# A change to a kernel

A Trainium2 kernel in raw Bass. Each change is traced through the code before it is run; then its result is given, and at the end why.

## The inputs

From the reference program:

~~~python
kernel_name = 'mk_seq_preln_d1_jaxref_r8_752ed8'
~~~

The reference program's inputs, by name, type and shape:

~~~text
L0_attn_x: float32 [8, 512, 128]
L0_attn_W_spec: float32 [128, 128]
L0_attn_W_decay: float32 [128, 64]
L0_attn_b_decay: float32 [64]
L0_attn_freqs: float32 [64]
L0_attn_W_out: float32 [128, 128]
L0_ffn_w_q: float32 [128, 2048]
L0_ffn_bn_gamma: float32 [2048]
L0_ffn_bn_beta: float32 [2048]
L0_ffn_keys: float32 [8, 32, 2, 128]
L0_ffn_down_embed: float32 [1024, 128]
L0_ffn_up_embed: float32 [1024, 128]
~~~

## The kernel

This version passes the check below. Parts that the changes do not touch are left out, as marked.

~~~python
from contextlib import ExitStack
import math
import concourse.bass as bass
from concourse import mybir
ALU = mybir.AluOpType
ACT = mybir.ActivationFunctionType
AX = mybir.AxisListType
F32 = mybir.dt.float32
F16 = mybir.dt.float16
BF16 = mybir.dt.bfloat16
U32 = mybir.dt.uint32
P = 128
D = 128
SEQ = 512
GROUPS = 8
TILES = SEQ // P
NTOK = GROUPS * SEQ
F = 64
H = 8
KD = 128
NK = 32
TOP = 8
HF = 2 * H
BROWS = 64 + HF
LO = 8
CH = TILES * H
COLS = SEQ // 2
EPS = 1e-5
ROUND = 1.5 * 2.0 ** 23
COARSE = 1.5 * 2.0 ** 10
WSCALE = 2.0 ** 14
RC, CC = 8, 2
RS, CS = P // RC, 2 * LO // CC
MID = (LO - 1) / 2.0
PAIRS = [(a, b) for a in range(TOP) for b in range(TOP) if (a + 1) * (b + 1) <= TOP]
NP = len(PAIRS)
SKIP = [(a + 1) * (b + 1) - 1 for a, b in PAIRS]
PLACE = [sum(TOP - k for k in SKIP[:c]) for c in range(NP + 1)]
AROWS = ((0, 1, 8), (1, 2, 4), (2, 4, 2), (4, 8, 1))
def wait(eng, sem, value):
    if isinstance(value, int) and value <= 0:
        return
    eng.wait_ge(sem, value)
class Chain:
    def __init__(self, eng, sem):
        self.eng, self.sem, self.n = eng, sem, 0
    def done(self, ins):
        ins.then_inc(self.sem, 1)
        self.n += 1
        return self.n
    def wait(self, n):
        self.eng.wait_ge(self.sem, n)
    def restart(self):
        if self.n:
            self.wait(self.n)
            self.eng.sem_clear(self.sem)
        self.n = 0
def touch(dve, sem, value, cell):
    wait(dve, sem, value)
    dve.memset(cell, 0.0)
def steps(eng, nstages, body):
    first = nstages - 1 + (nstages - 1) % 2
    last = GROUPS - GROUPS % 2
    for s in range(first):
        body(s, s % 2)
    with eng.Fori(first // 2, last // 2) as i:
        for q in range(2):
            body(i * 2 + q, q)
    for s in range(last, GROUPS + nstages - 1):
        body(s, s % 2)
def active(s, lag):
    return not isinstance(s, int) or 0 <= s - lag < GROUPS
def tail(s):
    return isinstance(s, int) and s >= GROUPS
def portions(s):
    return ((0, 1), (1, 2)) if tail(s) else ((0, 2),)
def build(nc, x, w_spec, w_decay, b_decay, freqs, w_out, w_q, bn_gamma, bn_beta, keys, down, up, out):
    with ExitStack() as whole:
        def sb(name, shape, dt=F32, ctx=whole):
            return ctx.enter_context(nc.sbuf_tensor(name, shape, dt))
        def sem(name):
            return whole.enter_context(nc.semaphore(name))
        banks = [whole.enter_context(nc.psum_tensor(f"bank{i}", [P, 512], F32)) for i in range(8)]
# ... lines 84 to 105 left out
        with ExitStack() as ctx:
            def a(name, shape, dt=F32):
                return sb(name, shape, dt, ctx)
# ... lines 109 to 169 left out
            with nc.Block() as block:
# ... lines 171 to 185 left out
                TABLE_STEPS = 13
                LATE, LATE_FIRST = 9, 4
                W_FREQ, W_IN, W_LATE = 16 * 2, 16 * 10, 16 * 6
                @block.gpsimd
                def _(pool):
                    pool.memset(half_pow[:, :], -0.5)
                    pool.memset(eps_row[:, :], EPS)
                    pool.iota(pos_t[:, :], pattern=[[1, SEQ]], base=0, channel_multiplier=0,
                              allow_small_or_imprecise_dtypes=True).then_inc(tables, 1)
                    pool.memset(zeros[:, :], 0.0)
                    pool.memset(ones[:, :], 1.0)
# ... lines 197 to 202 left out
                    def body(s, q):
                        g, g1, g2, r = s, s - 1, s - 2, 1 - q
                        if active(s, 0):
                            wait(pool, aggr1, g + 1)
                            chain.wait(chain.done(pool.tensor_tensor(ve1[:, q, :], mv1[:, q, :, 1], eps_row[:, :], ALU.add)))
                            pool.tensor_tensor(rs1[:, q, :], ve1[:, q, :], half_pow[:, 0:TILES], ALU.pow).then_inc(rstd1, 1)
                        if active(s, 1):
                            wait(pool, rotated, g1 + 1)
                            wait(pool, scanned, g1 - 1)
                            pool.tensor_tensor(pin[:, r, :], rot1[:, r, :], rot2[:, r, :], ALU.add).then_inc(pin_done, 1)
                        if active(s, 1):
                            if isinstance(s, int) and s == 1:
                                pool.wait_ge(sines, 2)
                            wait(pool, scanned, g1 + 1)
                            wait(pool, out_mm, g1 - 1)
                            pool.tensor_tensor(gcos[:, r, :], state[:, r, :], cosT[:, :], ALU.mult).then_inc(rot_out, 1)
                        if active(s, 2):
                            wait(pool, aggr2, g2 + 1)
                            with_eps = chain.done(pool.tensor_tensor(ve2[:, q, :], mv2[:, q, :, 1], eps_row[:, :], ALU.add))
                            pool.tensor_scalar(nm2[:, q, :], mv2[:, q, :, 0], -1.0, None, ALU.mult)
                            chain.wait(with_eps)
                            chain.wait(chain.done(pool.tensor_tensor(rs2[:, q, :], ve2[:, q, :], half_pow[:, 0:TILES], ALU.pow)))
                            pool.tensor_tensor(sh2[:, q, :], nm2[:, q, :], rs2[:, q, :], ALU.mult).then_inc(rstd2, 1)
                        chain.restart()
                    chain = Chain(pool, pool_chain)
                    steps(pool, 3, body)
                @block.scalar
                def _(act):
                    for dst, src, to in ((freq[0:F, :], freqs.rearrange("(f a) -> f a", a=1), f_in),
# ... lines 232 to 235 left out
                        act.dma_start(dst, src).then_inc(to, 16)
                    def late_copies(n0, n1):
                        for n in range(n0, n1):
                            act.wait_ge(late_mm, n + 1)
# ... lines 240 to 247 left out
                            else:
                                dst, src = gbT[:, :], bank[:, 0:2 * HF]
                            act.copy(dst, src).then_inc(late_ev, 1)
                    def body(s, q):
                        g, g1, g2, g3, r = s, s - 1, s - 2, s - 3, 1 - q
                        if isinstance(s, int) and s == 1:
                            act.wait_ge(table_step, TABLE_STEPS)
                            act.activation(cosT[:, :], ph[:, 1, :], ACT.Sin, scale=6.2831850).then_inc(sines, 1)
                            act.activation(sinT[:, :], ph[:, 2, :], ACT.Sin, scale=sgn[:, 0:1]).then_inc(sines, 1)
                            act.wait_ge(w_in, W_IN)
                        if active(s, 1):
# ... lines 259 to 261 left out
                        if active(s, 3):
                            wait(act, xn2_psum, g3 + 1)
                            act.copy(xn2T_all[:, bass.ds(g3 * SEQ, SEQ)], tp2[:, :]).then_inc(xn2T_done, 1)
                        if active(s, 0):
                            wait(act, xn1_psum, g + 1)
                            act.copy(xn1T[:, q, :], tp1[:, :]).then_inc(xn1T_done, 1)
                        if isinstance(s, int) and s == GROUPS:
                            late_copies(0, LATE_FIRST)
# ... lines 270 to 279 left out
                def _(dve):
                    done = [0]
                    def then(ins):
                        ins.then_inc(table_step, 1)
                        done[0] += 1
                        dve.wait_ge(table_step, done[0])
                    dve.memset(half_off[0:64, :], MID)
                    dve.memset(half_off[64:P, :], MID + LO)
# ... lines 288 to 307 left out
                    def times_sines(g1, r):
                        wait(dve, out_mm, g1 - 1)
                        wait(dve, scanned, g1 + 1)
                        dve.tensor_tensor(gsin[:, r, :], state[:, r, :], sinT[:, :], ALU.mult).then_inc(rot_out2, 1)
                    def body(s, q):
                        g, g1, g2, r = s, s - 1, s - 2, 1 - q
                        def tile(group, c):
                            return x_sb[:, bass.ds(group * SEQ + c * P, P)]
                        if active(s, 0):
# ... lines 317 to 320 left out
                            for c in range(TILES):
                                ins = dve.bn_stats(st1[:, q, c, :], tile(g, c))
                            chain.wait(chain.done(ins))
                            for c in range(TILES):
                                ins = dve.bn_aggr(mv1[:, q, c, :], st1[:, q, c, :])
# ... lines 326 to 328 left out
                        if active(s, 1):
                            wait(dve, spec_mm, g1 + 1)
                            wait(dve, pin_done, g1 - 1)
                            dve.tensor_tensor(rot1[:, r, :], spec_u[:, :], cosT[:, :], ALU.mult)
                            dve.tensor_tensor(rot2[:, r, :], spec_s[:, :], sinT[:, :], ALU.mult).then_inc(rotated, 1)
                        if active(s, 0):
                            wait(dve, rstd1, g + 1)
# ... lines 336 to 342 left out
                        if active(s, 1):
# ... lines 344 to 346 left out
                            dve.tensor_tensor_scan(out=state[:, r, :], data0=decay[:, r, :], data1=pin[:, r, :],
                                                   initial=0.0, op0=ALU.mult, op1=ALU.add).then_inc(scanned, 1)
                        last = isinstance(s, int) and s >= GROUPS
                        if active(s, 1) and last:
                            times_sines(g1, r)
                        if active(s, 2):
                            wait(dve, out_mm, g2 + 1)
                            dve.tensor_tensor(x_sb[:, bass.ds(g2 * SEQ, SEQ)], out_p[:, :],
                                              x_sb[:, bass.ds(g2 * SEQ, SEQ)], ALU.add).then_inc(x1_done, 1)
                            touch(dve, x1_done, g2 + 1, idle[:, 2 * TILES + q:2 * TILES + q + 1])
                            for c in range(TILES):
                                ins = dve.bn_stats(st2[:, q, c, :], tile(g2, c))
                            chain.wait(chain.done(ins))
                            for c in range(TILES):
                                ins = dve.bn_aggr(mv2[:, q, c, :], st2[:, q, c, :])
# ... lines 362 to 374 left out
                def _(pe):
                    pe.wait_ge(consts, 2)
                    pe.matmul(gram_p[:, 0:P + 1], zeros[:, 0:P], zeros[:, :], start=True, stop=False)
                    def late_transposes(n0, n1):
                        pe.wait_ge(w_late, W_LATE)
                        for n in range(n0, n1):
# ... lines 381 to 395 left out
                    def norm2_products(g3, r):
                        wait(pe, xn2_done, g3 + 1)
                        for c in range(TILES):
                            pe.matmul(gram_p[:, 0:P + 1], xn2[:, r, c, 0:D], xn2[:, r, c, :], start=False, stop=False)
                        wait(pe, xn2T_done, g3)
                        for c in range(TILES):
                            m = pe.transpose(tp2[:, c * P:(c + 1) * P], xn2[:, r, c, 0:D], ident[:, :])
                        m.then_inc(xn2_psum, 1)
                    def state_product(g2, q):
                        wait(pe, rot_out, g2 + 1)
                        wait(pe, rot_out2, g2 + 1)
                        wait(pe, x1_done, g2)
                        for c in range(TILES):
                            pe.matmul(out_p[:, c * D:(c + 1) * D], gcos[:, q, c * P:(c + 1) * P], wout[:, :], start=True, stop=False)
                            m = pe.matmul(out_p[:, c * D:(c + 1) * D], gsin[:, q, c * P:(c + 1) * P], woutsw[:, :], start=False, stop=True)
                        m.then_inc(out_mm, 1)
                    def body(s, q):
                        g, g1, g2, g3, r = s, s - 1, s - 2, s - 3, 1 - q
                        if active(s, 1):
# ... lines 415 to 418 left out
                            pe.matmul(spec_u[:, :], wspec[:, :], xn1T[:, r, :], start=True, stop=True)
                            pe.matmul(spec_s[:, :], wswap[:, :], xn1T[:, r, :], start=True, stop=True).then_inc(spec_mm, 1)
                            wait(pe, decay_done, g1)
                            pe.matmul(dec_p[:, :], wdec[:, :], xn1T[:, r, :], start=True, stop=True).then_inc(decay_mm, 1)
                        if active(s, 2):
                            state_product(g2, q)
# ... lines 425 to 436 left out
                    steps(pe, 4, body)
                    pe.matmul(gram_p[:, 0:P + 1], zeros[:, 0:P], zeros[:, :], start=False, stop=True).then_inc(gram_done, 1)
            fold_t, fold_rs, fold_m, fold_b1, fold_ev = (sem("fold_t"), sem("fold_rs"), sem("fold_m"), sem("fold_b1"),
                                                         sem("fold_ev"))
            fold = sem("fold")
            blocks = sem("blocks")
            KEEP_BUSY = 8
            PER = 3
            SETS = [(b, range(b * PER, min((b + 1) * PER, HF))) for b in range((HF + PER - 1) // PER)]
            with nc.Block() as block:
                @block.sync
                def _(sp):
                    sp.wait_ge(xn2T_done, GROUPS)
                    for q in range(2):
                        sp.dma_start(xs[:, q, :], xn2T_all[:, q * SEQ:(q + 1) * SEQ]).then_inc(xs_in[q], 16)
                @block.vector
                def _(dve):
                    done = [0]
                    def then(ins):
                        ins.then_inc(fold, 1)
                        done[0] += 1
                        dve.wait_ge(fold, done[0])
                    dve.wait_ge(gram_done, 1)
                    then(dve.tensor_scalar(gram[:, :], gram_p[:, 0:P + 1], 1.0 / NTOK, None, ALU.mult))
# ... lines 461 to 474 left out
                    then(dve.tensor_tensor(normB3, gbT[:, HF:2 * HF].unsqueeze(1).to_broadcast([P, 3, HF]),
                                           stat[:, 6, :].unsqueeze(1).to_broadcast([P, 3, HF]), ALU.subtract))
                    then(dve.tensor_tensor(keysA[:, :, :], keysT[:, :, :], normA[:, :].unsqueeze(2).to_broadcast([P, HF, NK]), ALU.mult))
                    assert done[0] == 10
                    dve.wait_ge(fold_b1, 1)
                    then(dve.tensor_tensor(bias[:, 0, :], banks[6][0:BROWS, :], own_block[:, :], ALU.mult))
                    then(dve.tensor_copy(fold_b[:, :], bias[:, 0, :]))
                    then(dve.tensor_tensor(bias[:, 1, :], bias[:, 0, :], fold_b[:, :], ALU.subtract))
# ... lines 483 to 504 left out
                def _(pe):
                    pe.wait_ge(fold, 1)
                    for b, js in SETS:
                        for k, j in enumerate(js):
                            m = pe.matmul(banks[b][:, k * (P + 1):(k + 1) * (P + 1)], wq_sb[:, j * KD:(j + 1) * KD], gram[:, :],
                                          start=True, stop=True)
                        m.then_inc(fold_t, 1)
                    for n in range(KEEP_BUSY):
                        pe.matmul(banks[7][:, :], ident[:, :], keysT[:, :, :].rearrange("p j k -> p (j k)"), start=True, stop=True)
                    pe.wait_ge(fold, 9)
                    pe.matmul(banks[6][0:BROWS, :], normB[:, :], keysT[:, :, :].rearrange("p j k -> p (j k)"), start=True, stop=True).then_inc(fold_b1, 1)
                    pe.wait_ge(fold, 10)
                    for j in range(HF):
                        m = pe.matmul(banks[5][:, j * NK:(j + 1) * NK], wqT[:, j, :], keysA[:, j, :], start=True, stop=True)
                    m.then_inc(fold_m, 1)
                @block.scalar
                def _(act):
                    act.wait_ge(fold_m, 1)
                    act.copy(fold_M[:, :], banks[5][:, :]).then_inc(fold_ev, 1)
        with ExitStack() as ctx:
            def a(name, shape, dt=F32):
                return sb(name, shape, dt, ctx)
            sim = a("sim", [P, TILES, HF, NK])
            best = a("best", [P, 2, CH, TOP])
            bidx = a("bidx", [P, 2, CH, TOP], U32)
            idx = a("idx", [P, 2, 2, CH, TOP])
            cand = a("cand", [P, CH, NP])
            ecand = a("ecand", [P, CH, NP])
            top = a("top", [P, CH, TOP])
            posu = a("posu", [P, 2, CH, TOP], U32)
            gap = a("gap", [P, 2, CH, TOP])
            ex = a("ex", [P, CH, TOP])
            esum = a("esum", [P, CH])
            einv = a("einv", [P, CH])
            wslot = a("wslot", [P, CH, TOP])
            eslot = a("eslot", [P, CH, TOP])
            took = a("took", [P, PLACE[NP] * CH], F16)
            share = a("share", [P, 3, CH, TOP])
            sl = a("sl", [P, 3, COLS])
            rowid = a("rowid", [P, RC, COLS], F16)
            colid = a("colid", [P, CC, COLS], F16)
            whi = a("whi", [P, COLS], F16)
            wlo = a("wlo", [P, COLS], F16)
            X = a("X", [P, P, COLS], F16)
            Yhi = a("Yhi", [P, 2 * LO, COLS], F16)
            Ylo = a("Ylo", [P, 2 * LO, COLS], F16)
            act_g = a("act_g", [P, LO, SEQ])
            wsb = a("wsb", [P, LO, SEQ])
            simp, gp, wp, slot_p, up_p = banks[0:2], banks[2:4], banks[4:6], banks[6], banks[7]
            out_sent = sem("out_sent")
            sim_mm = [sem(f"sim_mm{c}") for c in range(TILES)]
            sim_ev = [sem(f"sim_ev{c}") for c in range(TILES)]
            g_mm, g_ev, w_mm, w_ev, up_mm = sem("g_mm"), sem("g_ev"), sem("w_mm"), sem("w_ev"), sem("up_mm")
            wg_done, wg_dve = sem("wg_done"), sem("wg_dve")
            axis_top, gap_done, exp_done, w_done = sem("axis_top"), sem("gap_done"), sem("exp_done"), sem("w_done")
            ranked, low_done = sem("ranked"), sem("low_done")
            e_done, slots_mm, slots_ev, idx_done = sem("e_done"), sem("slots_mm"), sem("slots_ev"), sem("idx_done")
            took_done, act_chain, first_numbers = sem("took_done"), sem("act_chain"), sem("first_numbers")
            built, fin = sem("built"), sem("fin")
            ACT_PAIRS = 8
            def taken(c):
                return took[:, PLACE[c] * CH:PLACE[c + 1] * CH].rearrange("p (m k) -> p m k", m=CH)
            def pair_numbers(eng, r, h):
                nh = h.stop - h.start
                k = 0
                for a0, a1, nb in AROWS:
                    n = (a1 - a0) * nb
                    o = ecand[:, h, k:k + n].rearrange("p c (a b) -> p c a b", b=nb)
                    ia = idx[:, r, 0, h, a0:a1].unsqueeze(3).to_broadcast([P, nh, a1 - a0, nb])
                    ib = idx[:, r, 1, h, 0:nb].unsqueeze(2).to_broadcast([P, nh, a1 - a0, nb])
                    eng.tensor_tensor(o, ia, ib, ALU.add)
                    k += n
                for c in range(ACT_PAIRS, NP):
                    ins = eng.tensor_scalar(taken(c)[:, h], posu[:, r, h, SKIP[c]:], float(c), None, ALU.is_equal)
                return ins
            def slot_bank(m0):
                return simp[0] if m0 else slot_p
            TAIL = GROUPS - 2
            DVE_TILES = {TAIL: (0, 1), TAIL + 1: (2, 3)}
            def tail_products(g, c):
                dve_does = c in DVE_TILES[g]
                count = 2 * (g - TAIL) + c % 2 + 1
                return (wg_dve, count) if dve_does else (wg_done, TAIL * TILES + count)
            NB = 8
            TB = COLS // NB
            with nc.Block() as block:
                @block.sync
                def _(sp):
                    def body(s, q):
                        wait(sp, sim_mm[TILES - 1], s - 1)
                        sp.dma_start(xs[:, q, :], xn2T_all[:, bass.ds(s * SEQ, SEQ)]).then_inc(xs_in[q], 16)
                    with sp.Fori(1, GROUPS // 2) as i:
                        for q in range(2):
                            body(i * 2 + q, q)
                    sp.wait_ge(out_sent, 16 * GROUPS)
                @block.tensor
                def _(pe):
                    pe.wait_ge(fold_ev, 2)
                    def model_width(s, g2, tiles):
                        if tiles[0] == 0:
                            wait(pe, fin, g2)
                        for c in tiles:
                            if not tail(s):
                                wait(pe, wg_done, g2 * TILES + c + 1)
                            else:
                                by, count = tail_products(g2, c)
                                pe.wait_ge(by, count)
                            pe.matmul(up_p[:, c * D:(c + 1) * D], ident_w[:, :], x_sb[:, bass.ds(g2 * SEQ + c * P, P)],
                                      start=True, stop=False)
                            for l in range(LO):
                                m = pe.matmul(up_p[:, c * D:(c + 1) * D], wsb[:, l, c * P:(c + 1) * P], up_sb[:, l, :],
                                              start=False, stop=(l == LO - 1))
                        if tiles[-1] == TILES - 1:
                            m.then_inc(up_mm, 1)
                    def body(s, q):
                        g, g1, g2 = s, s - 1, s - 2
                        if active(s, 0):
                            pe.wait_ge(xs_in[q], xs_count(s, q))
                            for c in range(TILES):
                                wait(pe, sim_ev[(c + 2) % TILES], g + 1 if c >= 2 else g)
                                pe.matmul(simp[c % 2][:, :], xs[:, q, c * P:(c + 1) * P], fold_M[:, :], start=True, stop=False)
                                pe.matmul(simp[c % 2][:, :], ones_b[:, :], fold_b[:, :], start=False, stop=True).then_inc(sim_mm[c], 1)
                        for m0, m1 in portions(s):
                            if active(s, 2) and m0 == 0:
                                for l in range(LO):
                                    wait(pe, g_ev, g2 * LO + max(l - 1, 0))
                                    pe.matmul(gp[l % 2][:, :], downT[:, l, :], xn2T_all[:, bass.ds(g2 * SEQ, SEQ)],
                                              start=True, stop=True).then_inc(g_mm, 1)
                            for b in range(m0 * NB // 2, m1 * NB // 2) if active(s, 2) else ():
                                if b == m0 * NB // 2:
                                    wait(pe, built, g2 * 2 + m1)
                                wait(pe, w_ev, g2 * NB + max(b - 1, 0))
                                for t in range(b * TB, (b + 1) * TB):
                                    o = wp[b % 2][:, (t % TB) * 2 * LO:(t % TB + 1) * 2 * LO]
                                    pe.matmul(o, X[:, :, t], Yhi[:, :, t], start=True, stop=False)
                                    m = pe.matmul(o, X[:, :, t], Ylo[:, :, t], start=False, stop=True)
                                m.then_inc(w_mm, 1)
                            if m0:
                                model_width(s, g2, (0, 1))
                            if active(s, 1):
                                wait(pe, e_done, g1 * 2 + m1)
                                wait(pe, w_done, g1 + 1)
                                wait(pe, slots_ev, g1 * 2)
                                if m0:
                                    pe.wait_ge(sim_ev[2], GROUPS)
                                for m2 in range(m0, m1):
                                    for k, src in enumerate((eslot, wslot)):
                                        m = pe.transpose(slot_bank(m0)[:, (2 * k + m2) * P:(2 * k + m2 + 1) * P],
                                                         src[:, 2 * m2 * H:2 * (m2 + 1) * H, :].rearrange("p c k -> p (c k)"), ident[:, :])
                                m.then_inc(slots_mm, m1 - m0)
                        if active(s, 2):
                            model_width(s, g2, (2, 3) if tail(s) else range(TILES))
                    def xs_count(s, q):
                        return (s - q) * 8 + 16
                    steps(pe, 3, body)
                @block.scalar
                def _(act):
                    chain = Chain(act, act_chain)
                    def similarities(g):
                        for c in range(TILES):
                            wait(act, sim_mm[c], g + 1)
                            wait(act, axis_top, g)
                            act.copy(sim[:, c, :, :], simp[c % 2][:, :].rearrange("p (j k) -> p j k", k=NK)).then_inc(sim_ev[c], 1)
                    def body(s, q):
                        g, g1, g2 = s, s - 1, s - 2
                        if active(s, 0) and not (isinstance(s, int) and s == 1):
                            similarities(g)
                        for m0, m1 in portions(s):
                            if active(s, 2) and m0 == 0:
                                if tail(s) and g2 > TAIL:
                                    for c in range(1, TILES, 2):
                                        by, count = tail_products(g2 - 1, c)
                                        act.wait_ge(by, count)
                                else:
                                    wait(act, wg_done, g2 * TILES)
                                for l in range(LO):
                                    wait(act, g_mm, g2 * LO + l + 1)
                                    act.activation(act_g[:, l, :], gp[l % 2][:, :], ACT.Gelu_apprx_tanh).then_inc(g_ev, 1)
                                wait(act, up_mm, g2)
                            for b in range(m0 * NB // 2, m1 * NB // 2) if active(s, 2) else ():
                                wait(act, w_mm, g2 * NB + b + 1)
                                t0 = (b * TB) % P
                                m2 = b * TB // P
                                dst = wsb[:, :, :].rearrange("p l (m r t) -> p m t r l", m=2, r=2)[:, m2, t0:t0 + TB, :, :]
                                act.copy(dst, wp[b % 2][:, :].rearrange("p (t r l) -> p t r l", r=2, l=LO)).then_inc(w_ev, 1)
                            if active(s, 1):
                                n0, n1 = m0 * P, m1 * P
                                bank = slot_bank(m0)
                                E_, W_ = bank[:, n0:n1], bank[:, COLS + n0:COLS + n1]
                                wait(act, slots_mm, g1 * 2 + m1)
                                wait(act, built, g1 * 2)
                                rounded = chain.done(act.activation(sl[:, 0, n0:n1], E_, ACT.Identity, bias=round_up[:, 0:1], scale=1.0 / LO))
                                act.activation(sl[:, 1, n0:n1], E_, ACT.Identity, bias=half_off[:, 0:1])
                                act.copy(whi[:, n0:n1], W_)
                                act.copy(sl[:, 2, n0:n1], W_)
                                chain.wait(rounded)
                                for j in range(RC):
                                    ins = act.activation(rowid[:, j, n0:n1], sl[:, 0, n0:n1], ACT.Identity, bias=unrow[:, j:j + 1])
                                ins.then_inc(slots_ev, m1 - m0)
                        if active(s, 0):
                            wait(act, axis_top, g + 1)
                            wait(act, e_done, g * 2 - 2)
                            act.activation(idx[:, q, 0, :, :], bidx[:, 0, :, :], ACT.Copy, scale=float(NK))
                            act.activation(idx[:, q, 1, :, :], bidx[:, 1, :, :], ACT.Identity, bias=low_off[:, 0:1]).then_inc(idx_done, 1)
                            if isinstance(s, int) and s == 0:
                                similarities(1)
                            wait(act, ranked, g + 1)
                            wait(act, e_done, g * 2)
                            for c in range(ACT_PAIRS):
                                ins = act.activation(taken(c), posu[:, q, :, SKIP[c]:], ACT.Abs, bias=pair_off[:, c:c + 1])
                            chain.wait(chain.done(ins))
                            o = took[:, 0:PLACE[ACT_PAIRS] * CH]
                            act.activation(o, o, ACT.Relu, bias=one[:, 0:1], scale=-1.0).then_inc(took_done, 1)
                            wait(act, gap_done, g + 1)
                            wait(act, w_done, g)
                            act.activation(ex[:, :, :], gap[:, q, :, :], ACT.Exp).then_inc(exp_done, 1)
                        if active(s, 2):
                            wait(act, up_mm, g2 + 1)
                            act.activation(x_sb[:, bass.ds(g2 * SEQ, SEQ)], up_p[:, :], ACT.Copy, scale=1.0 / WSCALE).then_inc(fin, 1)
                            wait(act, fin, g2 + 1)
                            act.dma_start(out[bass.ds(g2, 1)].rearrange("b (c p) d -> p (b c) d", p=P),
                                          x_sb[:, bass.ds(g2 * SEQ, SEQ)].rearrange("p (c d) -> p c d", d=D)).then_inc(out_sent, 16)
                        chain.restart()
                    steps(act, 3, body)
                @block.gpsimd
                def _(pool):
                    def numbers(g1, r, m0, m1):
                        h = slice(m0 * CH // 2, m1 * CH // 2)
                        nh = h.stop - h.start
                        if isinstance(g1, int) and g1 == 0:
                            pool.wait_ge(first_numbers, 1)
                        else:
                            chain.wait(chain.done(pair_numbers(pool, r, h)))
                        wait(pool, slots_mm, g1 * 2)
                        def add(c, shared, added):
                            chain.wait(max(shared, added))
                            return pool.tensor_tensor(eslot[:, h, SKIP[c]:], eslot[:, h, SKIP[c]:], share[:, c % 3, h, SKIP[c]:], ALU.add)
                        before = None
                        for c in range(NP):
                            if c == 0:
                                wait(pool, took_done, g1 + 1)
                            dst = share[:, c % 3, h, SKIP[c]:] if c else eslot[:, h, :]
                            ins = pool.tensor_tensor(dst, taken(c)[:, h], ecand[:, h, c:c + 1].to_broadcast([P, nh, TOP - SKIP[c]]), ALU.mult)
                            shared = chain.done(ins)
                            added = shared if before is None else chain.done(add(c - 1, before, added))
                            before = shared if c else None
                        add(NP - 1, before, added).then_inc(e_done, m1 - m0)
                    def body(s, q):
                        g1, g2, r = s - 1, s - 2, 1 - q
                        if active(s, 1):
                            wait(pool, ranked, g1 + 1)
                            wait(pool, exp_done, g1 - 1)
                            pool.tensor_tensor(gap[:, r, :, :], top[:, :, :], top[:, :, 0:1].to_broadcast([P, CH, TOP]),
                                               ALU.subtract).then_inc(gap_done, 1)
                        if active(s, 2) and not tail(s):
                            wait(pool, slots_ev, g2 * 2 + 2)
                            wait(pool, built, g2 * 2)
                            pool.tensor_tensor(wlo[:, :], sl[:, 2, :], whi[:, :], ALU.subtract).then_inc(low_done, 1)
                        if active(s, 1):
                            wait(pool, idx_done, g1 + 1)
                            for m0, m1 in portions(s):
                                numbers(g1, r, m0, m1)
                            chain.restart()
                        if active(s, 2):
                            wait(pool, g_ev, (g2 + 1) * LO)
                            for c in range(TILES):
                                if tail(s) and c in DVE_TILES[g2]:
                                    continue
                                wait(pool, w_ev, g2 * NB + NB // 2 * (c // 2 + 1))
                                w = wsb[:, :, c * P:(c + 1) * P]
                                pool.tensor_tensor(w, w, act_g[:, :, c * P:(c + 1) * P], ALU.mult).then_inc(wg_done, 1)
                    chain = Chain(pool, pool_chain)
                    steps(pool, 3, body)
                @block.vector
                def _(dve):
                    chain = Chain(dve, dve_chain)
                    def one_hots(g2, m0, m1):
                        n = slice(m0 * P, m1 * P)
                        wait(dve, slots_ev, g2 * 2 + m1)
                        column = chain.done(dve.scalar_tensor_tensor(out=colid[:, 0, n], in0=rowid[:, 0, n], scalar=-float(LO),
                                                                     in1=sl[:, 1, n], op0=ALU.mult, op1=ALU.add))
                        wait(dve, w_mm, g2 * NB - NB // 2 * (2 - m1))
                        if (m0, m1) != (0, 2):
                            dve.tensor_tensor(wlo[:, n], sl[:, 2, n], whi[:, n], ALU.subtract)
                        chain.wait(column)
                        columns = chain.done(dve.tensor_scalar(colid[:, 1, n], colid[:, 0, n], float(CS), None, ALU.subtract))
                        Xc = X[:, :, n].rearrange("p (j i) t -> p i j t", j=RC)
                        for i in range(RS):
                            dve.tensor_scalar(Xc[:, i], rowid[:, :, n], float(i), None, ALU.is_equal)
                        chain.wait(columns)
                        Yc = Ylo[:, :, n].rearrange("p (j i) t -> p i j t", j=CC)
                        for i in range(CS):
                            ins = dve.tensor_scalar(Yc[:, i], colid[:, :, n], float(i), None, ALU.is_equal)
                        chain.wait(chain.done(ins))
                        shape = [P, 2 * LO, (m1 - m0) * P]
                        dve.tensor_tensor(Yhi[:, :, n], Ylo[:, :, n], whi[:, n].unsqueeze(1).to_broadcast(shape), ALU.mult)
                        if (m0, m1) == (0, 2):
                            wait(dve, low_done, g2 + 1)
                        dve.tensor_tensor(Ylo[:, :, n], Ylo[:, :, n], wlo[:, n].unsqueeze(1).to_broadcast(shape),
                                          ALU.mult).then_inc(built, m1 - m0)
                    def softmax(g1):
                        wait(dve, exp_done, g1 + 1)
                        chain.wait(chain.done(dve.tensor_reduce(esum[:, :], ex[:, :, :], AX.X, ALU.add)))
                        chain.wait(chain.done(dve.reciprocal(einv[:, :], esum[:, :])))
                        wait(dve, slots_mm, g1 * 2)
                        dve.scalar_tensor_tensor(out=wslot[:, :, :], in0=ex[:, :, :], scalar=WSCALE,
                                                 in1=einv[:, :].unsqueeze(2).to_broadcast([P, CH, TOP]),
                                                 op0=ALU.mult, op1=ALU.mult).then_inc(w_done, 1)
                    def products(g2):
                        dve.wait_ge(g_ev, (g2 + 1) * LO)
                        dve.wait_ge(w_ev, g2 * NB + NB // 2 * (DVE_TILES[g2][0] // 2 + 1))
                        for c in DVE_TILES[g2]:
                            w = wsb[:, :, c * P:(c + 1) * P]
                            dve.tensor_tensor(w, w, act_g[:, :, c * P:(c + 1) * P], ALU.mult).then_inc(wg_dve, 1)
                    def body(s, q):
                        g, g1, g2, r = s, s - 1, s - 2, 1 - q
                        for m0, m1 in portions(s) if active(s, 2) else ():
                            one_hots(g2, m0, m1)
                            if tail(s) and m0 == 0 and active(s, 1):
                                softmax(g1)
                        early = isinstance(s, int) and s == 1
                        if active(s, 1) and not early and not tail(s):
                            softmax(g1)
                        if early:
                            dve.wait_ge(idx_done, 1)
                            dve.wait_ge(ranked, 1)
                            pair_numbers(dve, r, slice(0, CH)).then_inc(first_numbers, 1)
                        if tail(s):
                            products(g2)
                        if active(s, 0):
                            n = 2 * (TILES + 1)
                            touch(dve, idx_done, g, idle[:, n + q:n + q + 1])
                            touch(dve, e_done, g * 2 - 2, idle[:, n + 2 + q:n + 3 + q])
                            touch(dve, gap_done, g, idle[:, n + 4 + q:n + 5 + q])
                            for c in range(TILES):
                                touch(dve, sim_ev[c], g + 1, idle[:, 2 * c + q:2 * c + q + 1])
                                for j in range(HF):
                                    ins = dve.max(best[:, j // H, c * H + j % H, :], sim[:, c, j, :])
                            top_done = chain.done(ins)
                            if early:
                                softmax(g1)
                            chain.wait(top_done)
                            for c in range(TILES):
                                for j in range(HF):
                                    ins = dve.max_index(bidx[:, j // H, c * H + j % H, :], best[:, j // H, c * H + j % H, :], sim[:, c, j, :])
                            ins.then_inc(axis_top, 1)
                            k = 0
                            for a0, a1, nb in AROWS:
                                n = (a1 - a0) * nb
                                ins = dve.tensor_tensor(cand[:, :, k:k + n].rearrange("p c (a b) -> p c a b", b=nb),
                                                        best[:, 0, :, a0:a1].unsqueeze(3).to_broadcast([P, CH, a1 - a0, nb]),
                                                        best[:, 1, :, 0:nb].unsqueeze(2).to_broadcast([P, CH, a1 - a0, nb]), ALU.add)
                                k += n
                            sums = chain.done(ins)
                            chain.wait(sums)
                            for m in range(CH):
                                ins = dve.max(top[:, m, :], cand[:, m, :])
                            chain.wait(chain.done(ins))
                            for m in range(CH):
                                ins = dve.max_index(posu[:, q, m, :], top[:, m, :], cand[:, m, :])
                            ins.then_inc(ranked, 1)
                        chain.restart()
                    steps(dve, 3, body)
_INS = ['L0_attn_x', 'L0_attn_W_spec', 'L0_attn_W_decay', 'L0_attn_b_decay', 'L0_attn_freqs', 'L0_attn_W_out',
        'L0_ffn_w_q', 'L0_ffn_bn_gamma', 'L0_ffn_bn_beta', 'L0_ffn_keys', 'L0_ffn_down_embed', 'L0_ffn_up_embed']
_OUTS = [((GROUPS, SEQ, D), 'float32')]
def kernel(**inputs):
    import numpy as _np
    import concourse.bacc as _bacc
    from concourse import mybir as _mybir
    from concourse.bass_utils import run_bass_kernel_spmd as _run
    nc = _bacc.Bacc("TRN2", target_bir_lowering=False, num_devices=1)
    arrays, args = {}, []
    for name in _INS:
        v = _np.ascontiguousarray(inputs[name])
        arrays[f"in_{name}_dram"] = v
        args.append(nc.dram_tensor(f"in_{name}_dram", v.shape, _mybir.dt.from_np(v.dtype), kind="ExternalInput").ap())
    for i, (shape, dtype) in enumerate(_OUTS):
        dt = _mybir.dt.from_np(_np.dtype(dtype))
        args.append(nc.dram_tensor(f"out_{i}_dram", shape, dt, kind="ExternalOutput").ap())
# ... lines 885 to 889 left out
~~~

## The check

Each version is built for the chip and then run in the instruction-level simulator with its race detector on. The run must end, and the outputs must be finite and agree with the reference within bounds. A version can fail by a data race, a semaphore race, a deadlock, NaN or inf, wrong values, a read of memory that it has not written, or a refusal by the build. The simulator fills memory that was never written with NaN and refuses most reads of bytes that still belong to an earlier tile.

## Change 1, to the kernel above

~~~diff
--- before.py
+++ after.py
@@ -557,7 +557,7 @@
             g_mm, g_ev, w_mm, w_ev, up_mm = sem("g_mm"), sem("g_ev"), sem("w_mm"), sem("w_ev"), sem("up_mm")
             wg_done, wg_dve = sem("wg_done"), sem("wg_dve")
             axis_top, gap_done, exp_done, w_done = sem("axis_top"), sem("gap_done"), sem("exp_done"), sem("w_done")
-            ranked, low_done = sem("ranked"), sem("low_done")
+            ranked, low_done, inverted = sem("ranked"), sem("low_done"), sem("inverted")
             e_done, slots_mm, slots_ev, idx_done = sem("e_done"), sem("slots_mm"), sem("slots_ev"), sem("idx_done")
             took_done, act_chain, first_numbers = sem("took_done"), sem("act_chain"), sem("first_numbers")
             built, fin = sem("built"), sem("fin")
@@ -577,6 +577,10 @@
                 for c in range(ACT_PAIRS, NP):
                     ins = eng.tensor_scalar(taken(c)[:, h], posu[:, r, h, SKIP[c]:], float(c), None, ALU.is_equal)
                 return ins
+            def weights(eng, g1):
+                wait(eng, slots_mm, g1 * 2)
+                eng.tensor_tensor(wslot[:, :, :], ex[:, :, :], einv[:, :].unsqueeze(2).to_broadcast([P, CH, TOP]),
+                                  ALU.mult).then_inc(w_done, 1)
             def slot_bank(m0):
                 return simp[0] if m0 else slot_p
             TAIL = GROUPS - 2
@@ -695,8 +699,8 @@
                                 wait(act, built, g1 * 2)
                                 rounded = chain.done(act.activation(sl[:, 0, n0:n1], E_, ACT.Identity, bias=round_up[:, 0:1], scale=1.0 / LO))
                                 act.activation(sl[:, 1, n0:n1], E_, ACT.Identity, bias=half_off[:, 0:1])
-                                act.copy(whi[:, n0:n1], W_)
-                                act.copy(sl[:, 2, n0:n1], W_)
+                                act.activation(whi[:, n0:n1], W_, ACT.Copy, scale=WSCALE)
+                                act.activation(sl[:, 2, n0:n1], W_, ACT.Copy, scale=WSCALE)
                                 chain.wait(rounded)
                                 for j in range(RC):
                                     ins = act.activation(rowid[:, j, n0:n1], sl[:, 0, n0:n1], ACT.Identity, bias=unrow[:, j:j + 1])
@@ -764,7 +768,10 @@
                             wait(pool, idx_done, g1 + 1)
                             for m0, m1 in portions(s):
                                 numbers(g1, r, m0, m1)
-                            chain.restart()
+                        if not isinstance(s, int):
+                            wait(pool, inverted, g1)
+                            weights(pool, g1)
+                        chain.restart()
                         if active(s, 2):
                             wait(pool, g_ev, (g2 + 1) * LO)
                             for c in range(TILES):
@@ -802,14 +809,17 @@
                             wait(dve, low_done, g2 + 1)
                         dve.tensor_tensor(Ylo[:, :, n], Ylo[:, :, n], wlo[:, n].unsqueeze(1).to_broadcast(shape),
                                           ALU.mult).then_inc(built, m1 - m0)
-                    def softmax(g1):
+                    def softmax(g1, whole):
                         wait(dve, exp_done, g1 + 1)
-                        chain.wait(chain.done(dve.tensor_reduce(esum[:, :], ex[:, :, :], AX.X, ALU.add)))
-                        chain.wait(chain.done(dve.reciprocal(einv[:, :], esum[:, :])))
-                        wait(dve, slots_mm, g1 * 2)
-                        dve.scalar_tensor_tensor(out=wslot[:, :, :], in0=ex[:, :, :], scalar=WSCALE,
-                                                 in1=einv[:, :].unsqueeze(2).to_broadcast([P, CH, TOP]),
-                                                 op0=ALU.mult, op1=ALU.mult).then_inc(w_done, 1)
+                        summed = chain.done(dve.tensor_reduce(esum[:, :], ex[:, :, :], AX.X, ALU.add))
+                        wait(dve, w_done, g1)
+                        chain.wait(summed)
+                        inverse = dve.reciprocal(einv[:, :], esum[:, :])
+                        if whole:
+                            chain.wait(chain.done(inverse))
+                            weights(dve, g1)
+                        else:
+                            inverse.then_inc(inverted, 1)
                     def products(g2):
                         dve.wait_ge(g_ev, (g2 + 1) * LO)
                         dve.wait_ge(w_ev, g2 * NB + NB // 2 * (DVE_TILES[g2][0] // 2 + 1))
@@ -821,10 +831,10 @@
                         for m0, m1 in portions(s) if active(s, 2) else ():
                             one_hots(g2, m0, m1)
                             if tail(s) and m0 == 0 and active(s, 1):
-                                softmax(g1)
+                                softmax(g1, True)
                         early = isinstance(s, int) and s == 1
                         if active(s, 1) and not early and not tail(s):
-                            softmax(g1)
+                            softmax(g1, False)
                         if early:
                             dve.wait_ge(idx_done, 1)
                             dve.wait_ge(ranked, 1)
@@ -842,7 +852,7 @@
                                     ins = dve.max(best[:, j // H, c * H + j % H, :], sim[:, c, j, :])
                             top_done = chain.done(ins)
                             if early:
-                                softmax(g1)
+                                softmax(g1, True)
                             chain.wait(top_done)
                             for c in range(TILES):
                                 for j in range(HF):
~~~

### Trace

1. The hunks in order:
   - New semaphore `inverted`.
   - New helper `weights(eng, g1)`: waits `slots_mm`, reads `ex` and `einv`, writes `wslot`, increments `w_done`.
   - Scalar: `whi` and `sl[:, 2]` are copied from the slot bank with scale `WSCALE`.
   - Pool: `weights` is added when `s` is not an int, with a wait on `inverted`. `chain.restart()` moves out one level.
   - Vector: `softmax(g1, whole)` gains `wait(dve, w_done, g1)`, and either calls `weights` or increments `inverted`.
   - The three calls pass True (tail), False (steady) and True (early).

2. Who handles each group. `steps(…, 3, body)` gives `first` = 2 and `last` = 8: int s = 0, 1, then Fori over i = 1..3 (s = 2..7), then int s = 8, 9.
   - s=1: vector early, whole, g1=0.
   - s=2..7: vector calls `softmax(g1, False)` for g1=1..6, and pool calls `weights` for g1=1..6.
   - s=8: `tail(s)` with m0=0 calls `softmax(7, True)` on vector; pool skips because 8 is an int.
   - s=9: `active(s, 1)` is false.

   Each of the eight groups gets one `w_done` increment, total 8. Nothing is missed or doubled.

3. Count of `inverted`. The first increment comes at g1=1 and makes 1; pool waits `inverted >= 1` at g1=1. At g1=4 the value is 4, and at g1=6 it is 6. Group 0 contributes none, which matches `wait(pool, inverted, g1)` rather than g1+1. No off-by-one.

4. `w_done` now has two incrementing engines. Could a wait be met by the wrong one?
   - Vector makes 1 (g1=0). Pool makes 2 at g1=1 only after `inverted >= 1`, and vector's reciprocal for g1=1 follows `wait(dve, w_done, 1)`. So 1 precedes 2.
   - Middle, g1=4: vector waits 4, increments `inverted` to 4, pool makes 5.
   - Last: `softmax(7, True)` waits `w_done >= 7`, which is pool's increment for group 6, and then makes 8.

   All increments form one chain, so the readers `wait(pe, w_done, g1 + 1)` and `wait(act, w_done, g)` have single meanings.

5. `einv` has one copy. Reciprocal(g1) writes it while pool's `weights(g1-1)` may still read it. Does anything stop this? `wait(dve, w_done, g1)` stands before the reciprocal, and w_done = g1 means `weights(g1-1)` completed. Pool's read of the new value follows `inverted`, attached to the reciprocal itself, so it fires on completion.

6. `esum`: the reduce for g1 is issued before the `w_done` wait, and the False branch leaves reciprocal(g1-1) without a chain wait. Can the reduce overwrite `esum` under it? The reduce follows `wait(dve, exp_done, g1 + 1)`. That increment is on exp(g1), issued after `wait(act, w_done, g)` with g = g1. That value needs `weights(g1-1)`, which needed `inverted >= g1-1` from that reciprocal (or, for g1-1 = 0, the chain wait in the whole branch). The WAR hazard is closed through three engines. The RAW from reduce to reciprocal is closed by `chain.wait(summed)`.

7. `ex`: pool reads it for group g1. Its writer exp(g1) was waited for by vector, and pool inherits that through `inverted`. The next writer, exp(g1+1), waits `w_done >= g1+1`, after pool's read and, by `chain.wait(summed)` before the reciprocal, after vector's reduce.

8. `wslot`: the old readers are the PE transposes of g1-1. `weights` waits `slots_mm >= g1 * 2`; at g1=1 this is 2, from group 0's `m.then_inc(slots_mm, m1 - m0)` with 2; at g1=7 it is 14. This also orders vector's write at g1=0 before pool's at g1=1, and pool's at 6 before vector's at 7. PE reads after `w_done >= g1+1`.

9. Vector no longer waits `slots_mm` in s=2..7. Did another vector write lean on it?
   - X and Y writes wait `w_mm`.
   - `bidx` overwrites follow the touch on `idx_done`.
   - `top` follows the touch on `gap_done >= g`.
   - `posu[:, q]` follows the touch on `e_done >= 2g-2`, which covers numbers(g-2); its scalar reads precede `took_done`, which numbers waited for.
   - `best` and `cand` are vector's own.

   None used the removed wait.

10. Deadlock at a steady stage, s=4 (g1=3, g2=2).
    - Pool: gap(3), wlo(2), numbers(3), then waits `inverted >= 3`.
    - Vector: one_hots(2) needs `slots_ev >= 6` (act stage 3) and `low_done >= 3` (pool, already issued before numbers). Then `exp_done >= 4` needs gap(3), also before, and `w_done >= 3`, which is pool's stage 3.
    - Act's exp(3) at stage 3 also needs `e_done >= 6` from numbers(2) at pool stage 3.
    - PE's transposes for group 3 need pool's `weights(3)`; pool needs only `slots_mm >= 6`, from PE stage 3.

    Pool's stage 3 ends with products of g2=1, needing `g_ev` and `w_ev` from act stage 3, ahead of act's exp(3). Pool's stage 4 products follow `weights(3)`, and act reaches the matching copies without them. No edge returns to the waiting instruction. At s=8 vector waits `w_done >= 7` from pool stage 7, which needs nothing of vector stage 8.

11. `chain.restart()` on pool. At s=0 and s=9 `n` is 0, so nothing is emitted. At s=1, 2..7 and 8 it waits for n and clears. `weights` does not touch `pool_chain`, so no increment is in flight at the clear. The last `add` increments `e_done` only.

12. Values. Formerly ex·2^14·einv went through the transpose. Now ex·einv does, and `scale=WSCALE` is applied on the way out in fp32. The factor is a power of two, so results match except for irrelevant tiny subnormals. `whi` reaches at most 16384, inside fp16 range. Both `whi` and `sl[:, 2]` scale alike, so `wlo` stays their difference, and the final `1.0 / WSCALE` still fits. All groups, the vector-made 0 and 7 included, use the unscaled helper.

13. Legality. Pool's operands `wslot`, `ex` and `einv` are all SBUF fp32, and the broadcast form is already used by pool on `top`; the Trainium skill's PSUM page bars GpSimd from PSUM only. ACT.Copy with a scale reads PSUM and writes SBUF, within ScalarE's access. The name `whole` only shadows inside `softmax`. No new tensor is allocated.

14. Weighing. No fault was met. The riskiest access is vector's rewriting of the single `einv` while pool may be multiplying by it; `wait(dve, w_done, g1)` closes it. The `esum` reuse closes through `exp_done`. The forecast is that the version passes.

Verdict before the run: it passes the check (chance of passing: 94 in 100).

### Result

The version passed the check.

## Why change 1 passed

A near version deadlocked:

~~~text
DeadlockException: Deadlock detected!
simulate(): machine quiescent with 6 timeline(s) still parked — deadlock:
  Core 0: PL waits for an instruction of its own.
  The program has branches, so an instruction said to be still to come may never run.
  Core 0: PL is stuck at I-5818 (FusedRegOps, just before kernel.py:751): pool_chain (Sem132) is 1 and must be >= 39. PL I-4222 (TensorScalarPtr, kernel.py:578) adds 1 on each pass of its loop, and PL is stuck in that loop at I-5818; 155 more instructions would add to it.
[cut]
~~~

From that version to this one:

~~~diff
--- before.py
+++ after.py
@@ -772,5 +772,5 @@
                             wait(pool, inverted, g1)
                             weights(pool, g1)
-                            chain.restart()
+                        chain.restart()
                         if active(s, 2):
                             wait(pool, g_ev, (g2 + 1) * LO)
~~~

The easiest place to break was the pool's chain count. `Chain` counts `n` in Python while the kernel is built, but `pool_chain` counts at run time. A Fori body is traced once and run three times, so `n` must be 0 when it is entered, as the semaphore is at every later pass.

At int s = 1, `numbers` skips `pair_numbers` and takes `NP` + (`NP` - 2) = 20 + 18 = 38 counts. The passing version calls `chain.restart()` at body level, so that step waits for 38, clears the semaphore and sets `n` to 0. In the loop the first wait asks for 1.

The near version had the restart inside `if not isinstance(s, int)`. Then s = 1 left `n` at 38 and the traced q = 0 wait became 39. The first pass likely met it, with 38 left over plus 1. The restart in the loop then cleared the semaphore, and the second pass reached only 1. The message says exactly this: `pool_chain` "is 1 and must be >= 39", after the TensorScalarPtr that ends `pair_numbers`. Its 155 remaining increments are 77 in the two loop halves plus 78 at s = 8.

The rule comes from the code of `Chain` and `steps`. The split softmax holds separately, through `wait(dve, w_done, g1)` before the reciprocal.

On a chip. No chip run of this version is shown, and a pass in the simulator leaves that open.

The trace in hindsight. The forecast was right. Step 11 decided it: it has the restart wait and clear at s = 1, which is what the near version lost. It did not count the 38 left by group 0 or say what a carried count does to a loop traced once, and step 14 ranked `einv` as the main risk instead. Steps 4 to 8 close the new sharing of `einv`, `esum`, `ex` and `wslot`, and recount correctly.



The pass settles, for the simulator, the cycle question of step 10 and the two-engine `w_done` count of step 4. No step rested on a left-out line.

To carry over. When a change moves a counter reset near a branch on whether the step is unrolled, check that the build-time count is zero on entry to a loop body traced once, and that the semaphore has the same value at the start of every pass.
